# A change to a kernel

A Trainium2 kernel in raw Bass. Each change is traced through the code before it is run; then its result is given, and at the end why.

## The inputs

From the reference program:

~~~python
kernel_name = 'mk_flamingo_gated_d1_seqx_r4_3ad7b4'
~~~

The reference program's inputs, by name, type and shape:

~~~text
x: float32 [32, 100, 256]
ctx_1024: float32 [32, 361, 256]
mask_BxSxS2_bf1: bool [32, 100, 361]
g_xattn: float32 [1]
g_ffn: float32 [1]
L0_xattn_Wq: float32 [256, 256]
L0_xattn_bq: float32 [256]
L0_xattn_Wk: float32 [256, 256]
L0_xattn_bk: float32 [256]
L0_xattn_Wv: float32 [256, 256]
L0_xattn_bv: float32 [256]
L0_xattn_Wo: float32 [256, 256]
L0_xattn_bo: float32 [256]
L0_ffn_q_w: float32 [1024, 256]
L0_ffn_k_w: float32 [1024, 256]
L0_ffn_v_w: float32 [64, 256, 128]
L0_ffn_o_w: float32 [64, 128, 256]
L0_ffn_sel_v_w: float32 [64, 256]
L0_ffn_sel_o_w: float32 [64, 256]
L0_ffn_route_scale: float32 [1]
~~~

## The kernel

This version passes the check below. Parts that the changes do not touch are left out, as marked.

~~~python
from contextlib import ExitStack
import concourse.bass as bass
from concourse import mybir
F32 = mybir.dt.float32
F16 = mybir.dt.float16
U8 = mybir.dt.uint8
ALU = mybir.AluOpType
ACT = mybir.ActivationFunctionType
AX = mybir.AxisListType.X
NB, SQ, SK, D = 32, 100, 361, 256
T = NB * SQ
P = 128
NT = T // P
DC = D // P
XH, XD = 16, 16
XG = P // XD
# ... lines 17 to 22 left out
H, E, PD = 8, 8, 128
HE = H * E
WS = 64.0
# ... lines 26 to 34 left out
class Batch:
    def __init__(self, n, par, half):
        self.n, self.par, self.half = n, par, half
    def next(self):
        return Batch(self.n + 1, 1 - self.par, self.half + self.par)
    def before(self):
        return Batch(self.n - 1, 1 - self.par, self.half - (1 - self.par))
def fixed(n):
    return Batch(n, n % 2, n // 2)
# ... lines 44 to 61 left out
class Store:
    def __init__(self, nc, ctx):
        self.nc, self.ctx = nc, ctx
    def sbuf(self, name, shape, dt=F32):
        return self.ctx.enter_context(self.nc.sbuf_tensor(name, shape, dt))
    def psum(self, name, shape):
        return self.ctx.enter_context(self.nc.psum_tensor(name, shape, F32))
    def sem(self, name):
        return self.ctx.enter_context(self.nc.semaphore(name))
# ... lines 71 to 86 left out
def stage_queries(nc, k, sems, cross, x, g_xattn, g_ffn, wq_t, bq, ctx_t, weights, biases, q_parts):
    with ExitStack() as ctx:
        m, held = Store(nc, ctx), Store(nc, sems)
# ... lines 90 to 96 left out
        std, rstd, half = (m.sbuf(n, [P, NT]) for n in ("q_std", "q_rstd", "q_half"))
# ... lines 98 to 102 left out
        s_w = held.sem("q_s_w")
# ... lines 104 to 111 left out
        def sync(sp, between):
# ... lines 113 to 129 left out
            for g in range(4):
                between(g)
                cut = slice(g * T // 4, (g + 1) * T // 4)
# ... lines 133 to 164 left out
        def vector(dve, between):
            for t in range(NT):
                if t % 5 == 0:
                    dve.wait_ge(s_x[t // 5], 16)
                dve.bn_stats(st[:, t, :], xt[:, t, :]).then_inc(s_st, 1)
            dve.wait_ge(s_st, NT)
            for t in range(NT):
                dve.bn_aggr(mv[:, t, :], st[:, t, :]).then_inc(s_mv, 1)
            dve.wait_ge(s_mv, NT)
            rstd_steps(dve, mv, std, rstd, half, s_step, s_std, 0)
            def normalize(t, par):
                at_least(dve, s_t, t - 1)
                dve.tensor_scalar(xn[:, par, :], xt[:, t, :], mv[:, t, 0:1], rstd[:, t:t + 1],
                                  ALU.subtract, ALU.mult).then_inc(s_xn, 1)
            for t in range(NT):
                normalize(t, t % 2)
            dve.wait_ge(s_w, 32)
            for n in range(DC * NC):
                c, w = n % DC, n // DC
                dve.wait_ge(s_hi, n + 1)
                dve.scalar_tensor_tensor(
                    out=qlo[:, c, w * NW:(w + 1) * NW], in0=pq[:, n % 4, 0:NW],
                    scalar=bqc[:, c:c + 1], in1=qhi[:, c, w * NW:(w + 1) * NW],
                    op0=ALU.add, op1=ALU.subtract).then_inc(s_lo, 1)
                between(n)
        def scalar(act, between):
            act.wait_ge(s_g, 32)
            act.activation(k.tanh_g[:, :], k.tanh_g[:, :], ACT.Tanh).then_inc(s_tanh, 1)
            act.wait_ge(s_step, 1)
            act.activation(std[:, :], mv[:, :, 1], ACT.Sqrt).then_inc(s_std, 1)
            for t in range(NT):
                act.wait_ge(s_t, t + 1)
                act.activation(xnt[:, :, t * P:(t + 1) * P],
                               pt[:, t % 2, 0:DC * P].rearrange("p (c n) -> p c n", c=DC),
                               ACT.Copy).then_inc(s_xnt, 1)
            act.wait_ge(s_w, 32)
            for n in range(DC * NC):
                c, w = n % DC, n // DC
                act.wait_ge(s_q, n + 1)
                act.activation(qhi[:, c, w * NW:(w + 1) * NW], pq[:, n % 4, 0:NW],
                               ACT.Identity, bias=bqc[:, c:c + 1]).then_inc(s_hi, 1)
                between(n)
        def tensor(pe, between):
            pe.wait_ge(s_id, 2)
            for t in range(NT):
                pe.wait_ge(s_xn, t + 1)
                at_least(pe, s_xnt, t - 1)
                for c in range(DC):
                    last = pe.transpose(pt[:, t % 2, c * P:(c + 1) * P],
                                        xn[:, t % 2, c * P:(c + 1) * P], k.ident[:, :])
                last.then_inc(s_t, 1)
            pe.wait_ge(s_w, 32)
            pe.wait_ge(s_xnt, NT)
            for n in range(DC * NC):
                c, w = n % DC, n // DC
                at_least(pe, s_lo, n - 3)
                for kc in range(DC):
                    last = pe.matmul(pq[:, n % 4, 0:NW], wq[:, kc, c * P:(c + 1) * P],
                                     xnt[:, kc, w * NW:(w + 1) * NW],
                                     start=kc == 0, stop=kc == DC - 1)
                last.then_inc(s_q, 1)
                between(n)
        programs = Programs()
        programs.sync, programs.gpsimd = sync, gpsimd
        programs.vector, programs.scalar, programs.tensor = vector, scalar, tensor
        programs.s_weights, programs.s_split, programs.s_tanh = s_cw, s_clo, s_tanh
        programs.s_zero, programs.s_normalized, programs.s_stored = s_zero, s_xn, s_out
        return programs
def stage_cross(nc, k, sems, queries, cross, x, ctx_t, mask, q_parts, k_parts, big, mv, x1):
# ... lines 234 to 242 left out
    with ExitStack() as ctx:
        m, held = Store(nc, ctx), Store(nc, sems)
        wo, bkc, bvc, bor = cross.w[:, 2, :, :], cross.bkc, cross.bvc, cross.bor
        whi, wlo, ctxb, ctxh, ctxl = cross.whi, cross.wlo, cross.ctxb, cross.ctxh, cross.ctxl
# ... lines 247 to 292 left out
        def sync_programs(sp):
# ... lines 294 to 312 left out
            def stack_keys(b):
# ... lines 314 to 318 left out
                for part, landed in enumerate((s_kwh, s_kwl)):
                    sp.wait_ge(landed[b.par], 16 * (b.half + 1))
# ... lines 321 to 326 left out
            def store(b):
                sp.wait_ge(s_x1, b.n + 1)
                sp.dma_start(x1[bass.ds(b.n * SQ, SQ), :], x1b[:, b.n, :]).then_inc(s_st[b.par], 16)
            def start(g):
                if g == 0:
                    for par in range(2):
                        sp.sem_inc(s_ctx[par], 16)
                    sp.wait_ge(queries.s_normalized, NT)
# ... lines 335 to 354 left out
            def rest():
# ... lines 356 to 359 left out
                for par in range(2):
                    sp.wait_ge(s_st[par], 16 * NB // 2)
            return start, rest
        def gpsimd(pool):
            def split(b):
                pool.wait_ge(s_ctx[b.par], 16 * (b.half + 1))
# ... lines 366 to 369 left out
                pool.tensor_tensor(ctxl[:, b.par, :, :], ctxb[:, b.par, :, :], ctxh[:, b.par, :, :],
                                   ALU.subtract).then_inc(s_cl, 1)
# ... lines 372 to 374 left out
            def widen_mask(b):
                pool.wait_ge(s_mask[b.par], 16 * (b.half + 1))
                at_least(pool, s_sm, XH * (b.n - 1))
                pass_wait(pool, s_pass_pool)
                pool.tensor_scalar(mbias[:, b.par, :], mraw[:, b.par, :], BIG, -BIG,
                                   ALU.mult, ALU.add).then_inc(s_mb, 1)
            def bias_x(b):
                pool.wait_ge(s_x[b.par], 16 * (b.half + 1))
# ... lines 383 to 395 left out
        def vector_programs(dve):
            def bias_values():
# ... lines 398 to 400 left out
                for c in range(DC):
                    dve.tensor_scalar(bvb[:, c, :], ones[:, :], bvc[:, c:c + 1], None,
                                      ALU.mult).then_inc(s_bvb, 1)
            def key_lo(b, c):
                dve.wait_ge(s_khi, DC * b.n + c + 1)
                at_least(dve, s_kwl[b.par], 16 * b.half)
                dve.scalar_tensor_tensor(out=klo[:, b.par, c, :], in0=p_p[:, c, 0:SK],
                                         scalar=bkc[:, c:c + 1], in1=khi[:, b.par, c, :],
                                         op0=ALU.add, op1=ALU.subtract).then_inc(s_klo, 1)
# ... lines 410 to 432 left out
            def normalize(b):
# ... lines 434 to 436 left out
                dve.tensor_tensor(an[:, :], p_a[:, b.par, 0:DC * SQ], rt[:, :], ALU.mult).then_inc(s_an, 1)
            def residual(b):
                dve.wait_ge(s_o, b.n + 1)
                dve.wait_ge(s_xb, b.n + 1)
                dve.scalar_tensor_tensor(out=x1b[:, b.n, :], in0=p_a[0:SQ, b.par, 0:D],
                                         scalar=k.tanh_g[0:SQ, 0:1], in1=xbias[:, b.par, :],
                                         op0=ALU.mult, op1=ALU.add).then_inc(s_x1, 1)
# ... lines 444 to 456 left out
            def start(n):
# ... lines 458 to 462 left out
                elif n == 6:
                    dve.wait_ge(s_bo, 1)
                    dve.wait_ge(queries.s_tanh, 1)
                    dve.tensor_scalar(tgbo[:, :], p_p[:, 0, 0:D], k.tanh_g[:, 0:1], None,
                                      ALU.mult).then_inc(s_tg, 1)
# ... lines 468 to 499 left out
        def scalar_programs(act):
# ... lines 501 to 505 left out
            def values(b, c):
# ... lines 507 to 510 left out
                act.activation(vz[0:rows, b.par, c, :, 0:3:2, :],
                               p_p[0:rows, c % 2, 0:D].rearrange("p (j a d) -> p j a d", a=2, d=XD),
                               ACT.Copy, scale=1.0 / WS).then_inc(s_vz, 1)
# ... lines 514 to 564 left out
        def tensor_programs(pe):
# ... lines 566 to 589 left out
            def scores(b, h):
                if h == 0:
                    pe.wait_ge(s_kst[b.par], 128 * (b.half + 1))
                    pe.wait_ge(s_qst[b.par], 128 * (b.half + 1))
# ... lines 594 to 603 left out
            def attend(b, h):
# ... lines 605 to 615 left out
                for c in range(KC):
                    for n in range(first, h + 1):
                        head = HEAD[n]
                        row, col, odd = 32 * (head % XG // 2), SQ * (head // XG), head % 2
# ... lines 620 to 687 left out
        programs = Programs()
        programs.sync, programs.gpsimd = sync_programs, gpsimd
        programs.vector, programs.scalar, programs.tensor = vector_programs, scalar_programs, tensor_programs
# ... lines 691 to 719 left out
def stage_experts_in(nc, k, sems, big, mv, sel_t, q_t, k_t, v_t, rs, qk_out, v_out):
    with ExitStack() as ctx:
        m, held = Store(nc, ctx), Store(nc, sems)
        x1t = big[0:SQ, :].rearrange("p (b d) -> p b d", d=D)
# ... lines 724 to 743 stand in the diff
        tmp, tsum = rest[:, :, 0:4, :], rest[:, :, 4:6, :]
        tsum1 = m.sbuf("e_tsum1", [P, 2, PD])
        p_t = m.psum("e_pt", [P, 4, 512])
        p_v = m.psum("e_pv", [P, 2, 2, 512])
        p_q = p_v[:, :, :, :].rearrange("p a b n -> p (a b) n")
        s_vst = held.sems("e_s_vst", 5)
        s_sel, s_rs, s_wq, s_wk = (held.sem(f"e_s_{n}") for n in ("sel", "rs", "wq", "wk"))
        s_vw, s_qo = held.sems("e_s_vw", 2), held.sems("e_s_qo", 2)
        s_ord, s_step, s_std, s_xnp = (held.sem(f"e_s_{n}") for n in ("ord", "step", "std", "xnp"))
        s_whi, s_wlo, s_xn, s_t, s_xhi, s_xlo, s_l, s_p, s_g = (
            held.sem(f"e_s_{n}") for n in ("whi", "wlo", "xn", "tr", "xhi", "xlo", "l", "p", "g"))
        s_qk, s_qe, s_vhi, s_vlo, s_vp = (held.sem(f"e_s_{n}") for n in ("qk", "qe", "vhi", "vlo", "vp"))
        s_pass, s_go = held.sem("e_s_pass"), held.sem("e_s_go")
        s_even, s_odd, s_av, s_ds, s_ts, s_ts1, s_vo = (
            held.sem(f"e_s_{n}") for n in ("even", "odd", "av", "ds", "ts", "ts1", "vo"))
# ... lines 759 to 769 left out
        PARTS = NB // 8
        def sync(sp):
            for u in range(2):
                sp.sem_inc(s_qo[u], 16)
            sp.dma_start(sst[:, :, :], sel_t.rearrange("(c p) e -> p c e", p=P)).then_inc(s_sel, 16)
            sp.dma_start(rsb[:, :], rs.partition_broadcast(P)).then_inc(s_rs, 16)
            sp.dma_start(wst[:, 0, :, :], q_t.rearrange("(c p) n -> p c n", p=P)).then_inc(s_wq, 16)
            sp.dma_start(wst[:, 1, :, :], k_t.rearrange("(c p) n -> p c n", p=P)).then_inc(s_wk, 16)
            with sp.Fori(0, H) as i:
                for u in range(2):
                    sp.wait_ge(s_qe, QF + NC * (2 * i + u + 1))
                    sp.dma_start(qk_out[2 * i + u, :, :], qko[:, u, :]).then_inc(s_qo[u], 16)
# ... lines 782 to 804 stand in the diff
            pool.sem_inc(s_ts, 2)
            pool.sem_inc(s_vo, 2)
            pool.wait_ge(s_step, 6)
            for b in range(3, NB, 4):
                at_least(pool, s_t, b - 3)
                normalize(pool, b).then_inc(s_xnp, 1)
            for e in range(E):
                pool.memset(order[:, e:e + 1], float(E - e)).then_inc(s_ord, 1)
            for h in range(H):
                if h < 2:
                    pool.wait_ge(s_wlo, 2 + h)
                else:
                    pool.wait_ge(s_vlo, h - 1)
                pool.dma_start(wst[:, h % 2, :, :],
                             v_t[:, h * E * PD:(h + 1) * E * PD].rearrange("(c p) n -> p c n", p=P)
                             ).then_inc(s_vw[h % 2], 16)
            for u in range(2):
                pool.wait_ge(s_qo[u], 16 * (H + 1))
            def unit(i, g, t, hh):
                n = 50 * i + 2 * t + hh
                pool.wait_ge(s_av, 4 * n + 12)
                pool.tensor_tensor(tsum[:, hh, :, :], tmp[:, hh, 0:2, :], tmp[:, hh, 2:4, :],
                                   ALU.add).then_inc(s_ts, 1)
                pool.wait_ge(s_ts, n + 3)
                pool.wait_ge(s_vo, n + 1)
                pool.tensor_tensor(tsum1[:, hh, :], tsum[:, hh, 0, :], tsum[:, hh, 1, :],
                                   ALU.add).then_inc(s_ts1, 1)
                pool.wait_ge(s_ts1, n + 1)
# ... lines 833 to 845 stand in the diff
            def x_lo(t):
                bank, tok = turned(t)
                dve.wait_ge(s_xhi, t + 1)
                dve.tensor_tensor(xlo[:, :, tok], bank, xhi[:, :, tok], ALU.subtract).then_inc(s_xlo, 1)
            for t in range(NB):
# ... lines 851 to 855 left out
                if t == 1:
                    dve.wait_ge(s_whi, 1)
                    dve.scalar_tensor_tensor(out=slo[:, :, :], in0=sst[:, :, :], scalar=WS,
                                             in1=shi[:, :, :], op0=ALU.mult,
                                             op1=ALU.subtract).then_inc(s_wlo, 1)
            x_lo(NB - 2)
            x_lo(NB - 1)
            for w in range(2):
                dve.wait_ge(s_whi, 2 + w)
                dve.scalar_tensor_tensor(
                    out=qklo[:, :, w * H * PD:(w + 1) * H * PD], in0=wst[:, w, :, :], scalar=WS,
                    in1=qkhi[:, :, w * H * PD:(w + 1) * H * PD],
                    op0=ALU.mult, op1=ALU.subtract).then_inc(s_wlo, 1)
# ... lines 869 to 876 left out
            dve.wait_ge(s_p, NT)
            dve.wait_ge(s_ord, E)
# ... lines 879 to 891 left out
            step(dve.tensor_scalar(tot[:, :], tot[:, :], 1e-9, None, ALU.max))
            step(dve.reciprocal(tot[:, :], tot[:, :]))
            dve.wait_ge(s_rs, 16)
            step(dve.tensor_scalar(tot[:, :], tot[:, :], rsb[:, 0:1], None, ALU.mult))
            step(dve.tensor_scalar(tot[:, :], tot[:, :], 1.0 / WS, None, ALU.mult))
            step(dve.tensor_tensor(m1[:, :], m1[:, :], tot[:, :], ALU.mult))
            step(dve.tensor_tensor(m2[:, :], m2[:, :], tot[:, :], ALU.mult))
            step(dve.tensor_tensor(pick1, pick1, spread(m1), ALU.mult))
# ... lines 900 to 913 stand in the diff
                n = 50 * i + 2 * t + hh
                for e in range(4):
                    gate = k.gates[:, bass.ds(t * P + 2 * E * i + E * hh + e, 1)]
                    chain = s_even if e % 2 == 0 else s_odd
                    if e < 2:
                        if e == 0:
                            dve.wait_ge(s_vp, 2 * n + 1)
                            dve.wait_ge(s_ds, n + 1)
                        dve.tensor_scalar(acc[:, hh, e, :], p_v[:, hh, 0, e * PD:(e + 1) * PD], gate,
                                          None, ALU.mult).then_inc(chain, 1)
                    else:
                        dve.wait_ge(chain, 2 * n + 1)
                        last = dve.scalar_tensor_tensor(
                            out=acc[:, hh, e % 2, :], in0=p_v[:, hh, 0, e * PD:(e + 1) * PD],
                            scalar=gate, in1=acc[:, hh, e % 2, :], op0=ALU.mult, op1=ALU.add)
                        last.then_inc(chain, 1)
                dve.wait_ge(s_even, 2 * n + 2)
                dve.wait_ge(s_odd, 2 * n + 2)
# ... lines 932 to 941 stand in the diff
            act.wait_ge(s_sel, 16)
            act.activation(shi[:, :, :], sst[:, :, :], ACT.Copy, scale=WS).then_inc(s_whi, 1)
            def probabilities(t):
                act.wait_ge(s_l, t + 1)
                act.activation(big[:, t * P:(t + 1) * P], p_q[:, t % QF, 0:P], ACT.Sigmoid,
                               scale=1.0 / WS).then_inc(s_p, 1)
            for t in range(NB):
                bank, tok = turned(t)
                act.wait_ge(s_t, t + 1)
                act.activation(xhi[:, :, tok], bank, ACT.Copy).then_inc(s_xhi, 1)
                for n in logit_tiles(t, lag=1):
                    probabilities(n)
                if t >= NB // 2 and t % 2 == 0:
                    w, part = divmod((t - NB // 2) // 2, PARTS)
                    act.wait_ge((s_wq, s_wk)[w], 16)
                    cut = slice(part * H * PD // PARTS, (part + 1) * H * PD // PARTS)
# ... lines 958 to 971 left out
            act.sem_inc(s_av, 8)
            def unit(i, t, hh):
                n = 50 * i + 2 * t + hh
                act.wait_ge(s_vp, 2 * n + 2)
                act.wait_ge(s_ts, n + 1)
                for e in range(4):
# ... lines 978 to 987 stand in the diff
                    pe.wait_ge(s_wlo, 1)
                pe.wait_ge(s_xlo, -(-(t + 1) * P // SQ))
                at_least(pe, s_p, t - QF + 1)
                tok = slice(t * P, (t + 1) * P)
                for n, (c, a, b) in enumerate((c, a, b) for c in range(DC)
                                              for a, b in ((xhi, shi), (xhi, slo), (xlo, shi))):
# ... lines 994 to 1010 left out
            pe.wait_ge(s_p, NT)
# ... lines 1012 to 1023 left out
            pe.wait_ge(s_vlo, H)
            def unit(i, t, hh):
                n = 50 * i + 2 * t + hh
                for half in range(2):
                    if half == 0:
# ... lines 1029 to 1048 stand in the diff
    GB = 4
    GC = GB * SQ
    NGR = NB // GB
    TT = 3
    ACT_PAIRS = ((2,), (0, 3), (2,))
    DVE_PAIRS = tuple(tuple(q for q in range(4) if q not in a) for a in ACT_PAIRS)
    ACT_TURN, DVE_TURN = sum(map(len, ACT_PAIRS)), sum(map(len, DVE_PAIRS))
    ACT_HEAD = NGR * ACT_TURN + len(ACT_PAIRS[-1])
    DVE_HEAD = NGR * DVE_TURN + len(DVE_PAIRS[-1])
    PIECES = NGR // 2
    PIECE = E * D // PIECES
    class Tile:
        def __init__(self, h, j, place, last=False):
            self.t, self.last = j * TT + place, last
            self.place = TT - 1 if last else place
            self.act = h * ACT_HEAD + j * ACT_TURN + sum(map(len, ACT_PAIRS[:place]))
            self.dve = h * DVE_HEAD + j * DVE_TURN + sum(map(len, DVE_PAIRS[:place]))
    def slot(x, r):
# ... lines 1067 to 1080 stand in the diff
                tiles = [Tile(h, 2 * jj + u, p) for p in range(TT)]
                if more:
                    group(Batch(NGR * (h + 1) + 2 * jj + u, u, NGR // 2 * (h + 1) + jj),
                          [(lambda x=x: tile(h, buf, x)) for x in tiles])
                    if u == 0:
                        piece(h + 1, 1 - buf, jj)
# ... lines 1087 to 1106 left out
        head(H - 1, 1, False)
    with ExitStack() as ctx:
        m, held = Store(nc, ctx), Store(nc, sems)
        qb, kb = (m.sbuf(f"a_{n}", [P, 2, GC]) for n in "qk")
# ... lines 1111 to 1122 stand in the diff
        s_q, s_k, s_v = (held.sems(f"a_s_{n}", 2) for n in ("q", "k", "v"))
        s_s, s_mx, s_mxs, s_ex, s_rs, s_n, s_t, s_ext, s_c, s_hi, s_lo = (
            held.sem(f"a_s_{n}") for n in ("s", "mx", "mxs", "ex", "rs", "n", "t", "ext", "c", "hi", "lo"))
        s_x, s_y, s_w, s_whi, s_wlo = (held.sem(f"o_s_{n}") for n in ("x", "y", "w", "whi", "wlo"))
        s_g = experts.s_gates
# ... lines 1128 to 1133 stand in the diff
            h, tok = b.n // NGR, bass.ds(b.n % NGR * GC, GC)
            at_least(sp, s_s, b.n - 1)
# ... lines 1136 to 1156 stand in the diff
                             ).then_inc(s_x, 16)
            def groups(h, jj, last=False):
                for u in range(2):
                    b = Batch(NGR * h + 2 * jj + u, u, NGR // 2 * h + jj)
                    if not (last and u == 1):
                        load_qk(sp, b.next())
                    load_v(sp, b)
# ... lines 1164 to 1179 stand in the diff
                    weights(h, jj)
            with sp.Fori(0, NGR // 2 - 1) as jj:
                groups(H - 1, jj)
                weights(H - 1, jj)
            groups(H - 1, NGR // 2 - 1, last=True)
            weights(H - 1, NGR // 2 - 1)
            cuts = (0, 5, 10, 15, 20, NT - 1, NT)
            for start, end in zip(cuts, cuts[1:]):
                sp.wait_ge(s_end, end)
# ... lines 1189 to 1195 stand in the diff
                pool.tensor_tensor(rows, rows, rsum[:, b.par, :].unsqueeze(2).broadcast_to([SQ, GB, SQ]),
                                   ALU.mult).then_inc(s_n, 1)
            def tile(h, buf, x):
                pool.wait_ge(s_side, DVE_AHEAD + x.dve + len(DVE_PAIRS[x.place]))
                for r in range(len(ACT_PAIRS[x.place])):
                    for j in range(2):
                        n = 2 * (x.act + r) + j
                        pool.wait_ge(s_av, 2 * ACT_AHEAD + n + 1)
                        pool.wait_ge(s_pool, POOL_AHEAD + n)
                        pass_wait(pool, s_pass_pool)
                        pool.tensor_tensor(side[:, x.t, :], side[:, x.t, :],
                                           tmp[:, slot(x, r), j, :], ALU.add).then_inc(s_pool, 1)
            def group(b, tiles):
                for i, one in enumerate(tiles):
                    one()
                    if i == 0:
# ... lines 1212 to 1223 stand in the diff
                dve.tensor_reduce(out=mx[:, b.par, :], in_=p_s[0:SQ, b.par, 0:GC].rearrange(
                    "p (i s) -> p i s", i=GB), axis=AX, op=ALU.max).then_inc(s_mx, 1)
                dve.wait_ge(s_mx, b.n + 1)
                at_least(dve, s_ex, b.n - 1)
                dve.tensor_scalar(mxs[:, b.par, :], mx[:, b.par, :], -SCALE, None,
                                  ALU.mult).then_inc(s_mxs, 1)
# ... lines 1230 to 1237 left out
            def low(b, col):
                dve.wait_ge(s_hi, b.n + 1)
                dve.tensor_tensor(clo[:, col], p_c[:, 0:GC], chi[:, col],
                                  ALU.subtract).then_inc(s_lo, 1)
            def tile(h, buf, x):
                dve.wait_ge(s_pool, 2 * (x.act + len(ACT_PAIRS[x.place])))
                for r, q in enumerate(DVE_PAIRS[x.place]):
                    n = x.dve + r
                    dve.wait_ge(s_p, 4 * NT * h + 4 * x.t + q + 1)
                    for j, (into, chain, ahead) in enumerate(((main, s_main, 0),
# ... lines 1248 to 1251 left out
                        dve.scalar_tensor_tensor(
                            out=into[:, x.t, :], in0=p_y[:, q, j, :], scalar=gate,
                            in1=into[:, x.t, :], op0=ALU.mult, op1=ALU.add).then_inc(chain, 1)
            def group(b, tiles):
                maxima(b)
                if not is_first(b):
                    copy_ext(b.before())
                if tiles:
                    tiles[0]()
                invert(b)
                if not is_first(b):
                    low(b.before(), place(b.before()))
                for one in tiles[1:]:
                    one()
            def piece(h, buf, jj):
                dve.wait_ge(s_whi, PIECES * h + jj + 1)
                cut = bass.ds(jj * PIECE, PIECE)
# ... lines 1269 to 1276 stand in the diff
                copy_ext(b)
                low(b, place(b))
            def end(x):
                dve.wait_ge(s_pool, POOL_AHEAD + 2 * (x.act + len(ACT_PAIRS[x.place])))
                dve.wait_ge(s_main, x.dve + len(DVE_PAIRS[x.place]))
# ... lines 1282 to 1288 stand in the diff
                act.wait_ge(s_mxs, b.n + 1)
                at_least(act, s_t, b.n - 1)
                for i in range(GB):
                    cut = slice(i * SQ, (i + 1) * SQ)
                    last = act.activation(ex[:, b.par, cut], p_s[0:SQ, b.par, cut], ACT.Exp,
# ... lines 1294 to 1296 left out
            def high(b, col):
                act.wait_ge(s_c, b.n + 1)
                act.activation(chi[:, col], p_c[:, 0:GC], ACT.Copy).then_inc(s_hi, 1)
            def tile(h, buf, x):
                for r, q in enumerate(ACT_PAIRS[x.place]):
                    act.wait_ge(s_p, 4 * NT * h + 4 * x.t + q + 1)
                    if r == 0:
                        before = len(ACT_PAIRS[-1 if x.last else (x.place - 1) % TT])
                        act.wait_ge(s_pool, POOL_AHEAD + 2 * (x.act - before))
                    for j in range(2):
                        gate = k.gates[:, bass.ds(x.t * P + HE + h * E + 2 * q + j, 1)]
                        act.activation(tmp[:, slot(x, r), j, :], p_y[:, q, j, :], ACT.Copy,
                                       scale=gate).then_inc(s_av, 1)
            def group(b, tiles):
                exps(b)
                if tiles:
                    tiles[0]()
                if not is_first(b):
                    high(b.before(), place(b.before()))
                for one in tiles[1:]:
                    one()
            def piece(h, buf, jj):
# ... lines 1319 to 1331 stand in the diff
                at_least(pe, s_ex, b.n - 1)
                for i in range(GB):
                    cut = slice(i * SQ, (i + 1) * SQ)
                    last = pe.matmul(p_s[0:SQ, b.par, cut], qb[:, b.par, cut], kb[:, b.par, cut],
                                     start=True, stop=True)
                last.then_inc(s_s, 1)
            def turn(b):
                pe.wait_ge(s_n, b.n + 1)
                at_least(pe, s_ext, b.n)
                for i in range(GB):
                    cut = slice(i * SQ, (i + 1) * SQ)
                    last = pe.transpose(p_t[0:SQ, cut], ex[:, b.par, cut], k.ident[0:SQ, 0:SQ])
                last.then_inc(s_t, 1)
            def attend(b):
                pe.wait_ge(s_v[b.par], 16 * (b.half + 1))
                pe.wait_ge(s_ext, b.n + 1)
                at_least(pe, s_lo, b.n)
                for i in range(GB):
                    cut = slice(i * SQ, (i + 1) * SQ)
                    last = pe.matmul(p_c[:, cut], vb[:, b.par, i, :], ext[:, cut], start=True, stop=True)
                last.then_inc(s_c, 1)
            def tile(h, buf, x):
                if x.place == 0:
                    pe.wait_ge(s_wlo, PIECES * (h + 1))
                    pe.wait_ge(s_lo, NGR * h + NGR - 1)
                if not x.last and x.place == TT - 1:
                    pe.wait_ge(s_lo, NGR * h + NGR)
                before = TT - 1 if x.place == 0 or x.last else x.place - 1
                for q in range(4):
                    if q in ACT_PAIRS[before]:
                        left = len(ACT_PAIRS[before]) - 1 - ACT_PAIRS[before].index(q)
                        pe.wait_ge(s_av, 2 * (ACT_AHEAD + x.act - left))
# ... lines 1364 to 1366 left out
                    cut = slice(2 * D * q, 2 * D * (q + 1))
# ... lines 1368 to 1372 left out
            def group(b, tiles):
                scores(b)
                if not is_first(b):
                    turn(b.before())
                if tiles:
                    tiles[0]()
                if not is_first(b):
                    attend(b.before())
                for one in tiles[1:]:
                    one()
            def rest():
# ... lines 1384 to 1393 stand in the diff
    with nc.Block() as block:
        @block.sync
# ... lines 1396 to 1419 stand in the diff
    k = Constants()
    m = Store(nc, ctx)
    k.ident = m.sbuf("ident", [P, P])
    k.tanh_g = m.sbuf("tanh_g", [P, 2])
    k.gates = m.sbuf("gates", [P, NT * 2 * HE])
# ... lines 1425 to 1431 left out
    c.whi, c.wlo = (m.sbuf(f"c_w{n}", [P, 2, DC, D], F16) for n in ("hi", "lo"))
# ... lines 1433 to 1438 left out
def flamingo(nc, x, ctx_t, mask, g_xattn, g_ffn, wq, bq, wk, bk, wv, bv, wo, bo, sel, qw, kw, vw, ow, rs, y):
# ... lines 1440 to 1446 left out
    with ExitStack() as ctx, ExitStack() as sems:
        k = constants(nc, ctx)
        with ExitStack() as inner:
# ... lines 1450 to 1457 left out
            e = stage_experts_in(nc, k, sems, big, mv, sel, qw, kw, vw, rs, qk, v)
# ... lines 1459 to 1496 left out
~~~

## The check

Each version is built for the chip and then run in the instruction-level simulator with its race detector on. The run must end, and the outputs must be finite and agree with the reference within bounds. A version can fail by a data race, a semaphore race, a deadlock, NaN or inf, wrong values, a read of memory that it has not written, or a refusal by the build. The simulator fills memory that was never written with NaN and refuses most reads of bytes that still belong to an earlier tile.

## Change 1, to the kernel above

~~~diff
--- before.py
+++ after.py
@@ -724,20 +724,22 @@
         prob = big[:, 0:T].rearrange("p (g e) -> p g e", e=E)
         pick2 = big[:, T:2 * T].rearrange("p (g e) -> p g e", e=E)
         pick1 = k.gates[:, :].rearrange("p (g e) -> p g e", e=E)
-        xhi, xlo = (m.sbuf(f"e_x{n}", [P, DC, T], F16) for n in ("hi", "lo"))
-        std, rstd, half = (m.sbuf(n, [SQ, NB]) for n in ("e_std", "e_rstd", "e_half"))
         wst = m.sbuf("e_wst", [P, 2, DC, H * PD])
+        qkhi, qklo = (m.sbuf(f"e_qk{n}", [P, DC, 2 * H * PD], F16) for n in ("hi", "lo"))
         sst = m.sbuf("e_sst", [P, DC, P])
         shi, slo = (m.sbuf(f"e_s{n}", [P, DC, P], F16) for n in ("hi", "lo"))
-        qkhi, qklo = (m.sbuf(f"e_qk{n}", [P, DC, 2 * H * PD], F16) for n in ("hi", "lo"))
-        vhi, vlo = (m.sbuf(f"e_v{n}", [P, DC, HE * PD], F16) for n in ("hi", "lo"))
+        std, rstd, half = (m.sbuf(n, [SQ, NB]) for n in ("e_std", "e_rstd", "e_half"))
+        m1, m2, top, tot = (m.sbuf(f"e_{n}", [P, NT * 2 * H]) for n in ("m1", "m2", "top", "tot"))
+        order = m.sbuf("e_order", [P, E])
+        rsb = m.sbuf("e_rs", [P, 1])
+        VW = 2 * E * PD
+        vw = m.sbuf("e_vw", [P, H // 2 * 2 * DC * VW], F16)
+        vhalf = vw[:, :].rearrange("p (i w c n) -> p i w c n", i=H // 2, w=2, n=VW)
+        xhi, xlo = (m.sbuf(f"e_x{n}", [P, DC, T], F16) for n in ("hi", "lo"))
         out = m.sbuf("e_out", [P, 2 * T])
         qko = out[:, :].rearrange("p (u t) -> p u t", u=2)
         vout = out[:, :].rearrange("p (t a d) -> p t a d", a=2, d=PD)
         xn = out[0:SQ, 0:4 * D].rearrange("p (b d) -> p b d", d=D)
-        order = m.sbuf("e_order", [P, E])
-        rsb = m.sbuf("e_rs", [P, 1])
-        m1, m2, top, tot = (m.sbuf(f"e_{n}", [P, NT * 2 * H]) for n in ("m1", "m2", "top", "tot"))
         acc = m.sbuf("e_acc", [P, 2, 2, PD])
         dsum = m.sbuf("e_dsum", [P, 2, PD])
         rest = big[:, 2 * T:2 * T + 12 * PD].rearrange("p (a e d) -> p a e d", a=2, d=PD)
@@ -782,23 +784,20 @@
             for u in range(2):
                 sp.wait_ge(s_qo[u], 16 * (H + 1))
             sp.wait_ge(s_vlo, H)
-        def sync_values(sp, between):
-            def stores(i):
+        def sync_values(sp):
+            def store(i, g):
+                sp.wait_ge(s_vo, 50 * i + 10 * (g + 1) + 2)
+                sp.dma_start(
+                    v_out[640 * g:640 * g + 640, bass.ds(i * 2 * PD, 2 * PD)].rearrange(
+                        "(t p) n -> p t n", p=P),
+                    vout[:, 5 * g:5 * g + 5, :, :].rearrange("p t a d -> p t (a d)")
+                ).then_inc(s_vst[g], 16)
+            with sp.Fori(0, H // 2 - 1) as i:
                 for g in range(5):
-                    sp.wait_ge(s_vo, 50 * i + 10 * (g + 1) + 2)
-                    sp.dma_start(
-                        v_out[640 * g:640 * g + 640, bass.ds(i * 2 * PD, 2 * PD)].rearrange(
-                            "(t p) n -> p t n", p=P),
-                        vout[:, 5 * g:5 * g + 5, :, :].rearrange("p t a d -> p t (a d)")
-                    ).then_inc(s_vst[g], 16)
-            with sp.Fori(0, H // 2 - 1) as i:
-                stores(i)
+                    store(i, g)
             for g in range(5):
                 sp.wait_ge(s_vst[g], 16 * 2)
-            between(sp)
-            stores(H // 2 - 1)
-            for g in range(5):
-                sp.wait_ge(s_vst[g], 16 * (1 + H // 2))
+            return lambda g: store(H // 2 - 1, g)
         def gpsimd(pool):
             for g in range(5):
                 pool.sem_inc(s_vst[g], 16)
@@ -833,13 +832,19 @@
                 pool.wait_ge(s_ds, n + 3)
                 pool.tensor_tensor(vout[:, t, hh, :], tsum1[:, hh, :], dsum[:, hh, :],
                                    ALU.add).then_inc(s_vo, 1)
-            with pool.Fori(0, H // 2) as i:
+            with pool.Fori(0, H // 2 - 1) as i:
                 for g in range(5):
                     pool.wait_ge(s_vst[g], 16 * i + 16)
                     pass_wait(pool, s_pass)
                     with pool.Fori(5 * g, 5 * g + 5) as t:
                         unit(i, g, t, 0)
                         unit(i, g, t, 1)
+            def last_pair(t):
+                if t % 5 == 0:
+                    pool.wait_ge(s_vst[t // 5], 16 * (H // 2))
+                unit(H // 2 - 1, t // 5, t, 0)
+                unit(H // 2 - 1, t // 5, t, 1)
+            return last_pair
         def vector(dve):
             dve.sem_inc(s_ds, 2)
             rstd_steps(dve, mv[0:SQ, :, :], std, rstd, half, s_step, s_std, 0)
@@ -900,14 +905,13 @@
             step(dve.tensor_tensor(pick2, pick2, spread(m2), ALU.mult))
             step(dve.tensor_tensor(pick1, pick1, pick2, ALU.add))
             for h in range(H):
-                cut = slice(h * E * PD, (h + 1) * E * PD)
+                cut = slice(h % 2 * E * PD, (h % 2 + 1) * E * PD)
+                vhi, vlo = (vhalf[:, h // 2, w, :, cut] for w in range(2))
                 dve.wait_ge(s_vw[h % 2], 16 * (h // 2 + 1))
-                dve.tensor_scalar(vhi[:, :, cut], wst[:, h % 2, :, :], WS, None,
-                                  ALU.mult).then_inc(s_vhi, 1)
+                dve.tensor_scalar(vhi, wst[:, h % 2, :, :], WS, None, ALU.mult).then_inc(s_vhi, 1)
                 dve.wait_ge(s_vhi, h + 1)
-                dve.scalar_tensor_tensor(out=vlo[:, :, cut], in0=wst[:, h % 2, :, :], scalar=WS,
-                                         in1=vhi[:, :, cut], op0=ALU.mult,
-                                         op1=ALU.subtract).then_inc(s_vlo, 1)
+                dve.scalar_tensor_tensor(out=vlo, in0=wst[:, h % 2, :, :], scalar=WS,
+                                         in1=vhi, op0=ALU.mult, op1=ALU.subtract).then_inc(s_vlo, 1)
             go = k.gates[:, :].rearrange("p (t a n) -> p t a n", a=2, n=HE)[:, :, 1, :]
             dve.tensor_scalar(go, go, k.tanh_g[:, 1:2], None, ALU.mult).then_inc(s_go, 1)
             def unit(i, t, hh):
@@ -932,10 +936,14 @@
                 dve.wait_ge(s_vo, n + 1)
                 dve.tensor_tensor(dsum[:, hh, :], acc[:, hh, 0, :], acc[:, hh, 1, :],
                                   ALU.add).then_inc(s_ds, 1)
-            with dve.Fori(0, H // 2) as i:
+            with dve.Fori(0, H // 2 - 1) as i:
                 with dve.Fori(0, NT) as t:
                     unit(i, t, 0)
                     unit(i, t, 1)
+            def last_pair(t):
+                unit(H // 2 - 1, t, 0)
+                unit(H // 2 - 1, t, 1)
+            return last_pair
         def scalar(act):
             act.wait_ge(s_step, 1)
             act.activation(std[:, :], mv[0:SQ, :, 1], ACT.Sqrt).then_inc(s_std, 1)
@@ -978,10 +986,14 @@
                     gate = k.gates[:, bass.ds(t * P + 2 * E * i + E * hh + 4 + e, 1)]
                     act.activation(tmp[:, hh, e, :], p_v[:, hh, 1, e * PD:(e + 1) * PD], ACT.Copy,
                                    scale=gate).then_inc(s_av, 1)
-            with act.Fori(0, H // 2) as i:
+            with act.Fori(0, H // 2 - 1) as i:
                 with act.Fori(0, NT) as t:
                     unit(i, t, 0)
                     unit(i, t, 1)
+            def last_pair(t):
+                unit(H // 2 - 1, t, 0)
+                unit(H // 2 - 1, t, 1)
+            return last_pair
         def tensor(pe):
             def logits(t):
                 if t == 0:
@@ -1029,20 +1041,26 @@
                         pe.wait_ge(s_ds, n + 1)
                     else:
                         pe.wait_ge(s_av, 4 * n + 4)
-                    col = 2 * E * PD * i + E * PD * hh + half * 512
-                    for j, (c, a, b) in enumerate((c, a, b) for c in range(DC)
-                                                  for a, b in ((xhi, vhi), (xhi, vlo), (xlo, vhi))):
+                    col = 2 * DC * VW * i + E * PD * hh + half * 512
+                    for j, (c, a, w) in enumerate((c, a, w) for c in range(DC)
+                                                  for a, w in ((xhi, 0), (xhi, 1), (xlo, 0))):
                         last = pe.matmul(p_v[:, hh, half, :], a[:, c, bass.ds(t * P, P)],
-                                         b[:, c, bass.ds(col, 512)], start=j == 0, stop=j == 3 * DC - 1)
+                                         vw[:, bass.ds(col + (w * DC + c) * VW, 512)],
+                                         start=j == 0, stop=j == 3 * DC - 1)
                     last.then_inc(s_vp, 1)
-            with pe.Fori(0, H // 2) as i:
+            with pe.Fori(0, H // 2 - 1) as i:
                 with pe.Fori(0, NT) as t:
                     unit(i, t, 0)
                     unit(i, t, 1)
+            def last_pair(t):
+                unit(H // 2 - 1, t, 0)
+                unit(H // 2 - 1, t, 1)
+            return last_pair
         programs = Programs()
         programs.sync, programs.sync_values, programs.gpsimd = sync, sync_values, gpsimd
         programs.vector, programs.scalar, programs.tensor = vector, scalar, tensor
-        programs.s_gates = s_go
+        programs.s_gates, programs.s_values_stored = s_go, s_vst
+        programs.s_gated_dve, programs.s_gated_act = s_ds, s_av
         return programs
 def stage_attention_out(nc, k, sems, experts, x1, qk, v, o_w, y):
     SCALE = PD ** -0.5 / WS ** 2
@@ -1067,14 +1085,13 @@
         return sum(map(len, ACT_PAIRS[:TT - 2 if x.last else x.place])) + r
     def place(b):
         return bass.ds(b.n % (2 * NGR) * GC, GC)
-    def attention_alone(eng, group, piece=lambda h, buf, jj: None):
-        for jj in range(2):
-            group(fixed(jj), ())
-            piece(0, 0, 2 * jj)
-            piece(0, 0, 2 * jj + 1)
-        with eng.Fori(1, NGR // 2) as jj:
-            group(Batch(2 * jj, 0, jj), ())
-            group(Batch(2 * jj + 1, 1, jj), ())
+    def first_head(eng, group, last_pair, piece=lambda h, buf, jj: None):
+        for b in range(NGR):
+            group(fixed(b), [(lambda t=t: last_pair(t)) for t in range(TT * b, TT * b + TT)])
+            if b < 2:
+                piece(0, 0, 2 * b)
+                piece(0, 0, 2 * b + 1)
+        last_pair(NT - 1)
     def heads(eng, group, tile, piece, rest, end=lambda x: None):
         def turns(h, buf, more, jj):
             for u in range(2):
@@ -1111,12 +1128,12 @@
         vb = m.sbuf("a_v", [SQ, 2, GB, PD])
         mx, mxs, sums, rsum = (m.sbuf(f"a_{n}", [SQ, 2, GB]) for n in ("mx", "mxs", "sums", "rsum"))
         ex, ext = m.sbuf("a_ex", [SQ, 2, GC]), m.sbuf("a_ext", [SQ, GC])
+        wst = m.sbuf("o_wst", [P, E * D])
+        tmp = m.sbuf("o_tmp", [P, ACT_TURN, 2, D])
         chi, clo = (m.sbuf(f"a_c{n}", [P, 2 * T], F16) for n in ("hi", "lo"))
+        whi, wlo = (m.sbuf(f"o_w{n}", [P, 2, E * D], F16) for n in ("hi", "lo"))
         main = m.sbuf("o_main", [P, NT, D])
         side = m.sbuf("o_side", [P, NT, D])
-        wst = m.sbuf("o_wst", [P, E * D])
-        whi, wlo = (m.sbuf(f"o_w{n}", [P, 2, E * D], F16) for n in ("hi", "lo"))
-        tmp = m.sbuf("o_tmp", [P, ACT_TURN, 2, D])
         p_s = m.psum("a_ps", [P, 2, 512])
         p_t, p_c = (m.psum(f"a_p{n}", [P, 512]) for n in "tc")
         p_y = m.psum("o_py", [P, 4, 2, D])
@@ -1128,6 +1145,7 @@
         s_p, s_av, s_main, s_side, s_pool, s_end = (
             held.sem(f"o_s_{n}") for n in ("p", "av", "main", "side", "pool", "end"))
         s_pass_pool, s_pass_sp = (held.sem(f"o_s_pass_{n}") for n in ("pool", "sp"))
+        s_clear = held.sem("o_s_clear")
         ACT_AHEAD, DVE_AHEAD = len(ACT_PAIRS[-1]), len(DVE_PAIRS[-1])
         POOL_AHEAD = 2 * ACT_HEAD
         def load_qk(sp, b):
@@ -1136,21 +1154,21 @@
             pass_wait(sp, s_pass_sp)
             sp.dma_start(qb[:, b.par, :], qk[h, :, tok]).then_inc(s_q[b.par], 16)
             sp.dma_start(kb[:, b.par, :], qk[h + H, :, tok]).then_inc(s_k[b.par], 16)
+        def load_piece(sp, h, jj):
+            sp.dma_start(wst[:, bass.ds(jj * PIECE, PIECE)],
+                         o_w[:, bass.ds(h * E * D + jj * PIECE, PIECE)]).then_inc(s_w, 16)
         def sync_first(sp):
             load_qk(sp, fixed(0))
             load_qk(sp, fixed(1))
+            for jj in range(PIECES):
+                load_piece(sp, 0, jj)
         def load_v(sp, b):
             h, tok = b.n // NGR, bass.ds(b.n % NGR * GC, GC)
             at_least(sp, s_c, b.n - 1)
             pass_wait(sp, s_pass_sp)
             sp.dma_start(vb[:, b.par, :, :], v[tok, bass.ds(h * PD, PD)].rearrange(
                 "(i q) d -> q i d", i=GB)).then_inc(s_v[b.par], 16)
-        def sync_second(sp):
-            load_v(sp, fixed(0))
-        def sync(sp):
-            def load_piece(h, jj):
-                sp.dma_start(wst[:, bass.ds(jj * PIECE, PIECE)],
-                             o_w[:, bass.ds(h * E * D + jj * PIECE, PIECE)]).then_inc(s_w, 16)
+        def sync(sp, store_values):
             def load_x1(g):
                 sp.dma_start(main[:, bass.ds(5 * g, 5), :],
                              x1[bass.ds(640 * g, 640), :].rearrange("(t p) d -> p t d", p=P)
@@ -1164,16 +1182,24 @@
             def weights(h, jj):
                 sp.wait_ge(s_wlo, PIECES * h + jj)
                 pass_wait(sp, s_pass_sp)
-                load_piece(h, jj)
-            for jj in range(PIECES):
-                load_piece(0, jj)
+                load_piece(sp, h, jj)
+            load_v(sp, fixed(0))
+            load_v(sp, fixed(1))
             load_qk(sp, fixed(2))
-            load_v(sp, fixed(1))
-            load_x1(0)
-            load_x1(1)
-            with sp.Fori(1, NGR // 2) as jj:
-                groups(0, jj)
-                load_x1(jj + 1)
+            for g in range(5):
+                load_x1(g)
+            stored = 0
+            for b in range(2, NGR):
+                load_qk(sp, fixed(b + 1))
+                load_v(sp, fixed(b))
+                while 5 * (stored + 1) < TT * b + 1:
+                    store_values(stored)
+                    stored += 1
+            while stored < 5:
+                store_values(stored)
+                stored += 1
+            for g in range(5):
+                sp.wait_ge(experts.s_values_stored[g], 16 * (1 + H // 2))
             with sp.Fori(1, H - 1) as h:
                 with sp.Fori(0, NGR // 2) as jj:
                     groups(h, jj)
@@ -1189,7 +1215,7 @@
                 sp.dma_start(y[P * start:P * end, :].rearrange("(t p) d -> p t d", p=P),
                              main[:, start:end, :]).then_inc(s_y, 16)
             sp.wait_ge(s_y, 16 * (len(cuts) - 1))
-        def gpsimd(pool):
+        def gpsimd(pool, last_pair):
             def normalize(b):
                 pool.wait_ge(s_rs, b.n + 1)
                 rows = ex[:, b.par, :].rearrange("p (i s) -> p i s", i=GB)
@@ -1212,12 +1238,15 @@
                         normalize(b)
                 if not tiles:
                     normalize(b)
-            def clear(h, buf, jj):
-                if jj == 2:
-                    pool.memset(side[:, :, :], 0.0).then_inc(s_pool, POOL_AHEAD)
-            attention_alone(pool, group, clear)
+            CLEARED = TT * (NGR - 1)
+            def beside(t):
+                last_pair(t)
+                if t % TT == 1 and t < CLEARED:
+                    pool.memset(side[:, t - 1:t - 1 + TT, :], 0.0).then_inc(s_clear, 1)
+            first_head(pool, group, beside)
+            pool.memset(side[:, CLEARED:NT, :], 0.0).then_inc(s_pool, POOL_AHEAD)
             heads(pool, group, tile, lambda h, buf, jj: None, lambda: None)
-        def vector(dve):
+        def vector(dve, last_pair):
             dve.sem_inc(s_side, DVE_AHEAD)
             def maxima(b):
                 dve.wait_ge(s_s, b.n + 1)
@@ -1269,8 +1298,9 @@
                 dve.scalar_tensor_tensor(out=wlo[:, buf, cut], in0=wst[:, cut], scalar=WS,
                                          in1=whi[:, buf, cut], op0=ALU.mult,
                                          op1=ALU.subtract).then_inc(s_wlo, 1)
-            attention_alone(dve, group, piece)
+            first_head(dve, group, last_pair, piece)
             dve.wait_ge(s_g, 1)
+            dve.wait_ge(s_clear, NGR - 1)
             dve.wait_ge(s_x, 80)
             def rest():
                 b = fixed(NB * H // GB - 1)
@@ -1282,7 +1312,7 @@
                 dve.tensor_tensor(main[:, x.t, :], main[:, x.t, :], side[:, x.t, :],
                                   ALU.add).then_inc(s_end, 1)
             heads(dve, group, tile, piece, rest, end)
-        def scalar(act):
+        def scalar(act, last_pair):
             act.sem_inc(s_av, 2 * ACT_AHEAD)
             def exps(b):
                 at_least(act, s_rs, b.n - 1)
@@ -1319,13 +1349,13 @@
                 act.wait_ge(s_w, 16 * (PIECES if isinstance(h, int) and h == 0 else PIECES * h + jj + 1))
                 cut = bass.ds(jj * PIECE, PIECE)
                 act.activation(whi[:, buf, cut], wst[:, cut], ACT.Copy, scale=WS).then_inc(s_whi, 1)
-            attention_alone(act, group, piece)
+            first_head(act, group, last_pair, piece)
             act.wait_ge(s_g, 1)
             def rest():
                 b = fixed(NB * H // GB - 1)
                 high(b, place(b))
             heads(act, group, tile, piece, rest)
-        def tensor(pe):
+        def tensor(pe, last_pair):
             def scores(b):
                 pe.wait_ge(s_q[b.par], 16 * (b.half + 1))
                 pe.wait_ge(s_k[b.par], 16 * (b.half + 1))
@@ -1384,10 +1414,12 @@
                 b = fixed(NB * H // GB - 1)
                 turn(b)
                 attend(b)
-            attention_alone(pe, group)
+            first_head(pe, group, last_pair)
+            pe.wait_ge(experts.s_gated_dve, 2 + NT * H)
+            pe.wait_ge(experts.s_gated_act, 8 + 4 * NT * H)
             heads(pe, group, tile, lambda h, buf, jj: None, rest)
         programs = Programs()
-        programs.sync_first, programs.sync_second, programs.sync, programs.gpsimd = sync_first, sync_second, sync, gpsimd
+        programs.sync_first, programs.sync, programs.gpsimd = sync_first, sync, gpsimd
         programs.vector, programs.scalar, programs.tensor = vector, scalar, tensor
         return programs
 def stage_experts(nc, e, o):
@@ -1396,24 +1428,19 @@
         def _(sp):
             e.sync(sp)
             o.sync_first(sp)
-            e.sync_values(sp, o.sync_second)
-            o.sync(sp)
+            o.sync(sp, e.sync_values(sp))
         @block.gpsimd
         def _(pool):
-            e.gpsimd(pool)
-            o.gpsimd(pool)
+            o.gpsimd(pool, e.gpsimd(pool))
         @block.vector
         def _(dve):
-            e.vector(dve)
-            o.vector(dve)
+            o.vector(dve, e.vector(dve))
         @block.scalar
         def _(act):
-            e.scalar(act)
-            o.scalar(act)
+            o.scalar(act, e.scalar(act))
         @block.tensor
         def _(pe):
-            e.tensor(pe)
-            o.tensor(pe)
+            o.tensor(pe, e.tensor(pe))
 class Constants:
     pass
 def constants(nc, ctx):
~~~

### Trace

1. Hunks in order.
- 724: `vhi`/`vlo` become one `e_vw` with view `vhalf`; the expert buffers are reordered.
- 782: `sync_values` stores pairs 0 to 2 in the loop and returns `store(3, g)`.
- 833, 932, 978, 1029: each engine loops `i` over 0 to 2 and returns `last_pair(t)`. The 900 hunk writes `vhalf`; the PE reads `vw` by flat column.
- 1045: exports `s_vst`, `s_ds`, `s_av`.
- 1067: `first_head` puts three tiles of pair 3 into each of 8 groups.
- 1111: attention buffers are reordered.
- 1128 to 1189: loads and stores on sync are rescheduled.
- 1212, 1269, 1384: piecewise clears of `side`, `s_clear`, and two PE waits.
- 1396: plumbing.

2. Indexing of `vw`. The view is `(i w c n)` with i=4, w=2, c=2, n=2048, so 32768 fp16, the same 65536 bytes as old `vhi` plus `vlo`. The writer takes `vhalf[:, h // 2, w, :, cut]`, cut = (h%2)*1024. The reader uses `2*DC*VW*i + 1024*hh + 512*half + (w*DC+c)*VW`. For i=3, hh=1, half=1, w=1, c=1: 24576+1024+512+6144=32256, plus 512 is 32768, the end. The pairs (xhi,0),(xhi,1),(xlo,0) match hi*hi, hi*lo, lo*hi. Shapes [128,2,1024] agree with `wst[:, h % 2, :, :]`.

3. SBUF overlap is the central question, since pair 3 now lives beside the first head. Expert offsets from its base: `wst` 0–16384, qk –32768, `sst` –33792, `shi/slo` –34816, std group –35200, m group –41600, order and `rsb` to about 41664, `vw` –107200 (pair 3 from 90816), `xhi/xlo` –132800, `out` –158400, then `acc`, `dsum`, `tsum1`.
Attention offsets: q,k –6400, `vb` –10496, small –10624, `ex/ext` –15424, `wst` –23616, `tmp` –31808, `chi/clo` –57408, `whi/wlo` –73792, `main` –99392, `side` –124992.

4. Would `main` hit pair 3 of `vw`? With equal bases it would (90816 < 99392). But `e` is called inside `inner`, with `big` and `mv` passed in. `x1t` spans 8192 floats of `big`, so it is at least 32768 bytes; `mv` with 2 floats per batch adds about 256. The allocation lines of `big` and the call of `stage_attention_out` are left out. If attention starts where `big` starts, the expert base is about 33024. Then `vw` is 74688–140224, pair 3 starts near 123840, and `xhi` starts near 140224. The new order agrees with that placement: `rest` is `big` bytes 25600–31744, exactly under attention's `tmp`, while `chi` starts at 31808.

5. Under that placement, each early writer:
- `main` 73792–99392 covers the m tail, order, `rsb`, pairs 0 and 1. Its loads come after sync waited for `s_vo` at 50*2+50+2=152, all units of pairs 0 to 2, hence their matmuls. Closed.
- `side[0:21]` 99392–120896 covers pairs 1 and 2. The first clear follows pool's tile 1 of pair 3, which waited for `s_av`, raised after `s_vp` of units past 150. Closed.
- `side[21:25]` 120896–124992 does touch pair 3. It is cleared after `first_head`, whose last act is `last_pair(NT - 1)`; pool waited there for the ACT and DVE results of unit 199. Closed, and this explains `CLEARED`.
- Attention `wst` 15424–23616 lies on `pick2`; its DMAs follow `sp.wait_ge(s_vlo, H)`, raised by DVE after the gate steps. Closed.
- `whi/wlo` and `chi/clo` cover qk weights, `sst`, e `wst`, the m group: all finished before the PE passes `s_vlo, H`, and their writers follow pair-3 tiles.
- `tmp` over `rest`: ACT's first write in `heads` waits for `s_pool` >= 66-2=64. Before pool's memset it is 0, afterwards 66, so pool has finished its `tsum` reads.

6. PSUM. `p_s`, `p_t`, `p_c` take the first four banks, `e_pt`'s; `p_y` takes `p_v`'s. The first head never uses `p_y`. In `heads` the PE first waits for `s_ds` 2+200 and `s_av` 8+800: 200 units give 200 and 800 increments on top of 2 and 8. Both readers of `p_v` are covered.

7. Deadlock? Group b: PE scores(b), turn(b-1), tile 3b, attend(b-1), tiles 3b+1, 3b+2. ACT exps, tile, high, tiles. DVE maxima, ext, tile, invert, low, tiles. Pool tile, normalize, tiles.
- turn(b-1) needs pool's normalize(b-1), after tile 3(b-1) and DVE invert(b-1); both lie in the previous group.
- attend(b-1) needs copy_ext, before DVE's tile. high(b-1) needs attend, behind only tile 3b, whose results depend on units n-2. low needs high. No cycle.
- `piece` comes after groups 0 and 1; ACT's wait of 64 on `s_w` is met by four loads in `sync_first`. DVE waits for `s_whi` from ACT's piece, which needs no later DVE work.

8. Sync. load_qk(2) needs `s_s` 1. b=2: load_qk(3), load_v(2), then 5<7 gives store 0, needing tiles 0–4, inside groups 0 and 1. b=4: store 1 needs tiles to 9, group 3; loads through qk 5 and v 4 are issued. b=5: 15<16, store 2, tiles to 14, group 4. b=7: 20<22, store 3, tiles to 19, group 6. Store 4 after. qk(8) is loaded at b=7, and head 1 begins with qk(9), v(8). Every needed load precedes each store wait.

9. Values in DRAM. Head 0 columns belong to pair 0. Pool writes pair 1 only after `s_vst[g]` >= 32, so sync's wait of 32 means store 0 landed rather than a mix. Pair 3's stores touch columns of heads 6 and 7; later heads wait for 80. Pool's `last_pair` waits for 64, reached by 16 plus three stores; the fourth cannot be in flight yet.

10. Clears. t=1,4,...,19 gives 7 increments, matching `NGR - 1`; rows 0–20 then 21–24. DVE waits for `s_clear` 7, then for `s_pool` before its first tile. Pool's own reads of `side` wait for `s_side`. `main` waits for 80, five loads.

11. Are operands legal and is space enough? Pool touches only SBUF, and the reordering keeps the same byte sum. The bare pool wait in `last_pair` lacks `pass_wait`, whose body is left out; the `vout` write still follows the wait in program order.

12. Weighing: no fault is found in indexing, order, counts or banks. The riskiest access is the `main`/`side` overlay on `vw`, closed by `sp.wait_ge(s_vo, ...)` of pair 2 and by the late `side[:, CLEARED:NT, :]` clear; it rests on the unseen base of `big`. A data race there would be the likely alternative. The forecast is a pass.

Verdict before the run: it passes the check (chance of passing: 81 in 100).

### Result

The version passed the check. It also gave the right result on a Trainium2 chip.

## Why change 1 passed

A near version failed with a data race:

~~~text
RaceCondition: Single-core race (core 0)
WRITE(o_side) without proper synchronization with prior op READ(e_vw) which is PE instruction #8182, but this WRITE is only synchronized with PE instructions through #8179.
Prior Instruction I-14300 :  PE Matmult out=[dt.float32@e_pv_set:[[2048, 128], [1, 512]]] in=[dt.float16@e_vw_set+24576:[[32768, 128], [1, 512]], dt.float16@e_xlo_set+2944:[[6400, 128], [1, 128]]] start_tensor_calc=False stop_tensor_calc=False tile_size=(128, 128) tile_position=(0, 0) 
Current Instruction I-6040 :  PL Memset out=[dt.float32@o_side_set+5376:[[6400, 128], [1, 768]]] mode=Const constant=0  update:S[o_s_clear]++1
~~~

From that version to this one:

~~~diff
--- before.py
+++ after.py
@@ -1061,4 +1061,5 @@
         programs.vector, programs.scalar, programs.tensor = vector, scalar, tensor
         programs.s_gates, programs.s_values_stored = s_go, s_vst
+        programs.s_gated_dve, programs.s_gated_act = s_ds, s_av
         return programs
 def stage_attention_out(nc, k, sems, experts, x1, qk, v, o_w, y):
@@ -1238,10 +1239,11 @@
                 if not tiles:
                     normalize(b)
+            CLEARED = TT * (NGR - 1)
             def beside(t):
                 last_pair(t)
-                if t % TT == 1:
+                if t % TT == 1 and t < CLEARED:
                     pool.memset(side[:, t - 1:t - 1 + TT, :], 0.0).then_inc(s_clear, 1)
             first_head(pool, group, beside)
-            pool.memset(side[:, NT - 1:NT, :], 0.0).then_inc(s_pool, POOL_AHEAD)
+            pool.memset(side[:, CLEARED:NT, :], 0.0).then_inc(s_pool, POOL_AHEAD)
             heads(pool, group, tile, lambda h, buf, jj: None, lambda: None)
         def vector(dve, last_pair):
@@ -1299,5 +1301,5 @@
             first_head(dve, group, last_pair, piece)
             dve.wait_ge(s_g, 1)
-            dve.wait_ge(s_clear, NGR)
+            dve.wait_ge(s_clear, NGR - 1)
             dve.wait_ge(s_x, 80)
             def rest():
@@ -1414,4 +1416,6 @@
                 attend(b)
             first_head(pe, group, last_pair)
+            pe.wait_ge(experts.s_gated_dve, 2 + NT * H)
+            pe.wait_ge(experts.s_gated_act, 8 + 4 * NT * H)
             heads(pe, group, tile, lambda h, buf, jj: None, rest)
         programs = Programs()
~~~

The weak place is the overlay of the output stage's `side` on pair 3 of `vw`, which the PE reads until the last unit, `n` = 199.

In the near version every `t % TT == 1` cleared three tiles. The message's write starts at `o_side_set+5376` and is 768 long: 21·256 and 3·256, so it is `side[:, 21:24, :]`, issued after `last_pair(22)`. The read is `e_vw_set+24576`, the first column of pair 3 (`2 * DC * VW * i` at i=3), with `e_xlo_set+2944`, which is 23·128, tile 23. Pool had waited for results only through unit 195 (150+44+1). Unit 196's matmuls may still be reading, so the simulator reports an unordered read and write.

Now `t < CLEARED` (21) stops the early clears at row 20. `pool.memset(side[:, CLEARED:NT, :], 0.0)` follows `first_head`, whose last call is `last_pair(NT - 1)`. There `unit` waits for `s_av` 4·199+12 = 808, raised after the last matmuls, and for `s_ds` 199+3 = 202. `s_clear` therefore reaches 7, and DVE waits for `NGR - 1`.

The rule comes from the message: an engine's write must be synchronized with another engine's prior reads of the same bytes. The added PE waits, `s_gated_dve` and `s_gated_act`, order the reads of `p_v` before `heads`; a version lacking only these is not run.

The trace in hindsight. Step 5 decided it: rows 21 to 24 reach pair 3 and are cleared only after unit 199. Steps 4 and 5, and the bank placement in step 6, rested on left-out allocation lines. The near message supports the SBUF base: at 33024, pair 3 starts at 90816+33024 = 123840, inside rows 21 to 23, which end at 99392+24·1024 = 123968. It does not print that address, so the exact base is likely. The pass settles, for the simulator, the open doubt about the bare `s_vst` wait without `pass_wait`; the separate chip result was right.

To carry over. When a later stage's buffers overlay an operand that is still streamed, find in bytes which slice of each clear reaches the live part, and check that the clearing engine has waited for the last reader, not just the reader of its current tile.
